# A change to a kernel

A Trainium2 kernel in Tile. Each change is traced through the code before it is run; then its result is given, and at the end why.

## The inputs

The reference program's inputs, by name, type and shape:

~~~text
x: float32 [32, 64, 512]
cond_2048: float32 [32, 512]
L0_cond_W_ih: float32 [512, 1536]
L0_cond_W_hh: float32 [512, 1536]
L0_cond_b_ih: float32 [1536]
L0_cond_b_hh: float32 [1536]
L0_attn_gamma: float32 [512]
L0_attn_Wq: float32 [512, 2048]
L0_attn_Wkv: float32 [512, 256]
L0_attn_Wo: float32 [2048, 512]
L0_cond2_coupling: float32 [512, 512]
L0_cond2_bias: float32 [512]
L0_ffn_w_gate: float32 [1408, 512]
L0_ffn_w_up: float32 [1408, 512]
L0_ffn_w_down: float32 [512, 1408]
L0_ffn_up_reorder_index: int32 [512]
L0_ffn_down_reorder_index: int32 [1408]
~~~

## The kernel

This version passes the check below. Parts that the changes do not touch are left out, as marked.

~~~python
import heapq
import itertools
from contextlib import ExitStack
import concourse.bass as bass
import concourse.tile as tile
from concourse import mybir
from concourse._compat import with_exitstack
F16 = mybir.dt.float16
F32 = mybir.dt.float32
BF16 = mybir.dt.bfloat16
I32 = mybir.dt.int32
AF = mybir.ActivationFunctionType
ALU = mybir.AluOpType
AX = mybir.AxisListType
PSUM = bass.MemoryType.PSUM
DRAM = bass.MemoryType.DRAM
P = 128
NB = 32
TB = 8
NT = NB * TB
D = 512
KC = D // P
H = 16
FF = 1408
FC = FF // P
WS = 256.0
IWS = 1.0 / WS
DT, EPS_F, ALPHA, BETA, CLAMP = 0.01, 0.08, 0.7, 0.8, 20.0
EXPO = 0x7F800000
FLOOR8 = 2.0**-6
ROUND8 = 1.5 * 2.0**20
class Plan:
    LAG = {"PE": 200.0, "V": 145.0, "S": 170.0, "G": 160.0, "SY": 0.0}
    OWN = {"PE": 0.0, "V": 130.0, "S": 145.0, "G": 105.0, "SY": 0.0}
    GROUP = 260.0
    TURNS = 8
    def __init__(self, tc):
        self.tc, self.ops, self.wr, self.rd, self.psum = tc, [], {}, {}, {}
        self.masks = {}
        self.group = None
    def region(self, ap):
        dims, size = ap.ap, ap.nbytes() // ap.size()
        key = (ap.tensor.name, ap.offset, dims, size)
        if key not in self.masks:
# ... lines 45 to 61 left out
    def touch(self, i, ap, wr, pre):
# ... lines 63 to 85 left out
        else:
            readers.setdefault(r, []).append(i)
    def add(self, eng, cost, call, out, ins, late=0.0, more=()):
        g = self.group
        if eng == "PE" and g and self.ops and self.ops[-1] is g and g["eng"] == "PE" and g["out"] == out.tensor.name \
# ... lines 91 to 104 left out
        op["pre"].discard(i)
    def place(self, pre, post, key):
        ops = self.ops
        wait = [len(p) for p in pre]
        ready, begin = [0.0] * len(ops), [0.0] * len(ops)
        soon = {e: [] for e in self.LAG}
# ... lines 111 to 116 left out
        for _ in ops:
# ... lines 118 to 131 left out
    def order(self):
# ... lines 133 to 135 left out
        for i in reversed(range(n)):
            o = ops[i]
            tail[i] += o["cost"]
            for j in o["pre"]:
                q = ops[j]
                lag = q["late"] + (self.OWN if q["eng"] == o["eng"] else self.LAG)[q["eng"]]
                pre[i].append((j, lag))
                post[j].append((i, lag))
                tail[j] = max(tail[j], tail[i] + lag)
        key, best = [-t for t in tail], None
        for _ in range(self.TURNS):
            end, begin, done = self.place(pre, post, key)
            if best is None or end < best[0]:
                best = end, begin, done
            key = [-(begin[i] + ops[i]["cost"]) for i in range(n)]
            back, begin, _ = self.place(post, pre, key)
            key = [-(begin[i] + ops[i]["cost"]) for i in range(n)]
        for o, t in zip(ops, best[1]):
            o["t"] = t
        return best[2]
    def run(self):
        with self.tc.manual_schedule():
            for i in self.order():
                for fn, a, kw in self.ops[i]["calls"]:
                    fn(*a, **kw)
class Space:
    def __init__(self, tile):
        self.base, self.pos, self.tags = tile, 0, {}
    def view(self, at, shape, dt):
        size = 2 if dt in (F16, BF16) else 4
        n = 1
        for d in shape[1:]:
            n *= d
        v = (self.base if dt == F32 else self.base.bitcast(dt))[:shape[0], at // size:at // size + n]
        names = "abcdef"[:len(shape) - 1]
        return v.rearrange(f"p ({' '.join(names)}) -> p {' '.join(names)}", **dict(zip(names, shape[1:]))), n * size
    def tile(self, shape, dt, name, tag=None, bufs=1):
        if tag is None or tag not in self.tags:
            at = []
            for _ in range(bufs):
                at.append(self.pos)
                self.pos += -(-self.view(0, shape, dt)[1] // 32) * 32
            assert self.pos <= 4 * self.base.shape[1], (name, self.pos)
            if tag is None:
                return self.view(at[0], shape, dt)[0]
            self.tags[tag] = [0, at, self.pos - at[-1]]
        t = self.tags[tag]
        t[0] += 1
        v, n = self.view(t[1][t[0] % len(t[1])], shape, dt)
        assert n <= t[2], name
        return v
class Engine:
    def __init__(self, plan, key, real):
        self.plan, self.key, self.real = plan, key, real
    def __getattr__(self, name):
        fn, key, plan = getattr(self.real, name), self.key, self.plan
        def call(out, *args, **kw):
            more = [kw["accum_out"]] if "accum_out" in kw else []
            ins = [getattr(a, "ap", a) if isinstance(a, bass.IndirectOffsetOnAxis) else a
                   for a in (*args, *(v for k, v in kw.items() if k != "accum_out"))]
            ins = [a for a in ins if isinstance(a, bass.AP)]
            n = out.size() // out.shape[0]
            late = 0.0
            if key == "PE":
                cost = max(25.0, 0.4375 * n)
                if ins[0].dtype == F32:
                    cost = max(213.0, 4 * cost)
                    cost = 4 * 0.4375 * max(n, 128)
            elif key == "V":
                n = max(n, ins[0].size() // ins[0].shape[0]) if ins else n
                sb = out.space != PSUM and all(a.space != PSUM for a in ins)
                cost = 68.0 + n * (6.5 if name == "reciprocal" else
                                   0.52 if sb and name in ("tensor_scalar", "tensor_copy", "memset") else 1.04)
                if any(a.size() == a.shape[0] for a in ins[1:]):
                    cost += 61.0
            elif key == "S":
                cost = (51.0 if ins[0].space == PSUM else 94.0) + 0.833 * n + (93.0 if len(ins) > 1 else 0.0)
            elif key == "G":
                if "dma" in name:
                    cost, late = 1040.0, 3000.0
                else:
                    cost = 148.0 + n * (2.1 if name == "tensor_tensor" else 0.94)
            else:
                cost, late = 560.0, 1600.0 + out.nbytes() / 150.0
            plan.add(key, cost, (fn, (out, *args), kw), out, ins, late, more)
        return call
@with_exitstack
def fused(ctx: ExitStack, tc: tile.TileContext, x, cond, wih, whh, bih, bhh, gamma,
# ... lines 224 to 226 left out
    V, S, G, PE, SY = (Engine(plan, k, e) for k, e in (
        ("V", nc.vector), ("S", nc.scalar), ("G", nc.gpsimd), ("PE", nc.tensor), ("SY", nc.sync)))
    NBLK = T // TB
    a_half = 0.5 * DT
    kS = a_half * IWS
    sb = ctx.enter_context(tc.tile_pool(name="sb", bufs=1))
    dram = ctx.enter_context(tc.tile_pool(name="dram", bufs=1, space=DRAM))
    psum = ctx.enter_context(tc.tile_pool(name="psum", bufs=1, space=PSUM))
    def block(name, size):
        return sb.tile([P, size // 4], F32, name=name)
    per = Space(block("per", 15 * 1024 + 128))
    keep = Space(block("keep", 28 * 1024))
    b_in, b_rec, b_att, b_mix = block("in", 32 * 1024 + 1024), block("rec", 33 * 1024 + 768), \
        block("att", 53 * 1024 + 256), block("mix", 45 * 1024 - 512)
    s_in, s_wo = Space(b_in), Space(b_in)
    s_rec, s_ffw = Space(b_rec), Space(b_rec)
    s_st, s_att = Space(b_att), Space(b_att)
    pa, pb = Space(b_mix), Space(b_mix)
    banks = [Space(psum.tile([P, 512], F32, name=f"bank{j}")) for j in range(8)]
    def psb_tile(j, shape=(P, 512), dt=F32):
        return banks[j].view(0, shape, dt)[0]
    nb, nbanks = [0], [2]
    def bank(shape=(P, 512), dt=F32):
        nb[0] += 1
        return psb_tile((6, 7, 5)[nb[0] % nbanks[0]], shape, dt)
    id32 = per.tile([P, P], F32, name="id32")
    id16 = per.tile([P, P], F16, name="id16")
    avg = per.tile([P, P], F32, name="avg")
    ones = per.tile([P, P], F32, name="ones")
    nhalf = per.tile([P, 2], F32, name="nhalf")
    cos_s = per.tile([P, T], F32, name="cos_s")
    sin_s = per.tile([P, T], F32, name="sin_s")
    mrow = per.tile([TB, P], BF16, name="mrow")
    mcol = per.tile([TB, 8, TB], BF16, name="mcol")
    gam = per.tile([P, KC], F32, name="gam")
    gam_s = per.tile([P, KC], F32, name="gam_s")
    def constants():
        SY.dma_start(id32, ident)
        S.copy(id16, id32)
        V.memset(avg, 1.0 / D)
        V.memset(ones, 1.0)
# ... lines 268 to 270 left out
        for dst, src, tag in ((mrow, rows, "mr"), (mcol.rearrange("p j t -> p (j t)"), mask, "mc")):
            st = s_st.tile([TB, P], F32, tag=tag, name=tag, bufs=1)
            sv = st[:, :src.shape[1]]
            SY.dma_start(sv, src)
            V.tensor_copy(dst, sv)
        SY.dma_start(gam, gamma)
        V.tensor_scalar(gam_s, gam, WS, None, ALU.mult)
    xn_d = [dram.tile([P, 2, KC, NT], F16, name=f"xn_d{n}") for n in range(NBLK)]
    x1_d = [dram.tile([P, KC, NT], F32, name=f"x1_d{n}") for n in range(NBLK)]
    v_d = [dram.tile([NT, 2, P], F16, name=f"v_d{n}") for n in range(NBLK)]
    wq_d = [dram.tile([P, KC, 2, P], F16, name=f"wq_d{h}") for h in range(H)]
    wgu_d = dram.tile([P, KC, 2, FF], F16, name="wgu_d")
    wdn_d = dram.tile([P, FC, D], F16, name="wdn_d")
    wo_d = [dram.tile([P, 2, D], F16, name=f"wo_d{h}") for h in range(H)]
    wsc = per.tile([P, 3, FC], F32, name="wsc")
    wsd = per.tile([P, KC], F32, name="wsd")
    umask = per.tile([P, KC], F32, name="umask")
    wkv_s = per.tile([P, KC, 2, 2 * P], F16, name="wkv_s")
    cpl = per.tile([P, KC, 2, D], F16, name="cpl")
    def split_w(dst, src, width, scale):
        for c0 in range(0, width, 1024):
            w = min(1024, width - c0)
            st = s_st.tile([P, 1024], F32, tag="wst", name="wst", bufs=6)
            SY.dma_start(st[:, :w], src[:, c0:c0 + w])
            hi, lo = dst[:, 0, c0:c0 + w], dst[:, 1, c0:c0 + w]
            S.activation(hi, st[:, :w], AF.Copy, scale=scale)
            V.scalar_tensor_tensor(lo, st[:, :w], scale, hi, ALU.mult, ALU.subtract)
    def quant(y, tmp, dst, e1, e2):
        V.tensor_scalar(tmp.bitcast(I32), y.bitcast(I32), EXPO, None, ALU.bitwise_and)
        V.tensor_scalar(tmp, tmp, FLOOR8, ROUND8, ALU.max, ALU.mult)
        e1.tensor_tensor(y, y, tmp, ALU.add)
        e2.tensor_tensor(dst, y, tmp, ALU.subtract)
    wih_s = s_in.tile([P, KC, 2, 3 * D], F16, name="wih_s")
    whh_s = s_rec.tile([P, KC, 2, 3 * D], F16, name="whh_s")
    brow = s_st.tile([1, 4, D], F32, name="brow")
    SY.dma_start(brow[:, 0:3, :], bih.rearrange("(o g d) -> o g d", o=1, g=3))
    SY.dma_start(brow[:, 3, :], bhh.rearrange("(o g d) -> o g d", o=1, g=3)[:, 2, :])
    brow2 = s_st.tile([1, 2, D], F32, name="brow2")
    SY.dma_start(brow2, bhh.rearrange("(o g d) -> o g d", o=1, g=3)[:, 0:2, :])
    V.tensor_tensor(brow[:, 0:2, :], brow[:, 0:2, :], brow2, ALU.add)
    bhl = pa.tile([2, 4, D], F16, name="bhl")
    blo = s_st.tile([1, 4, D], F16, name="blo")
# ... lines 313 to 315 left out
    one2 = s_rec.tile([2, P], F16, name="one2")
    V.memset(one2, 1.0)
    h0 = s_rec.tile([P, KC, NB], F32, name="h0")
    SY.dma_start(h0, cond.rearrange("(k p) b -> p k b", p=P))
    def load_x(n):
        xt = s_in.tile([P, KC, NT], F32, tag="xt", name="xt", bufs=1)
        SY.dma_start(xt, x[:, n * TB:(n + 1) * TB, :].rearrange("(k p) t b -> p k (t b)", p=P))
        xs = s_in.tile([P, KC, 2, NT], F16, tag="xs", name="xs", bufs=1)
        for k in range(KC):
            S.copy(xs[:, k, 0, :], xt[:, k, :])
            G.tensor_tensor(xs[:, k, 1, :], xt[:, k, :], xs[:, k, 0, :], ALU.subtract)
        return xs
    ST = 2 * NB
    def gates_in(q, xs):
        t0 = (q % 4) * ST
        pr = psb_tile(q % 2, (P, KC, 2, 2, NB))
        pz = psb_tile(2 + q % 2, (P, KC, 2, 2, NB))
        pn = psb_tile(5, (P, KC, ST))
        for g, out in ((0, lambda m: pr[:, m, :, 0, :]), (2, lambda m: pn[:, m, :]), (1, lambda m: pz[:, m, :, 0, :])):
            for m in range(KC):
                c = (g * KC + m) * P
                PE.matmul(out(m), bhl[:, g, m * P:(m + 1) * P], one2[:, :ST],
                          start=(m == 0), stop=False, skip_group_check=True)
                for k in range(KC):
                    for i, (wl, xl) in enumerate(((0, 0), (1, 0), (0, 1))):
                        PE.matmul(out(m), wih_s[:, k, wl, c:c + P], xs[:, k, xl, t0:t0 + ST],
                                  start=False, stop=(m == KC - 1 and k == KC - 1 and i == 2), skip_group_check=True)
        gn = s_rec.tile([P, KC, ST], F32, tag="gn", name="gn", bufs=2)
        S.copy(gn, pn)
        return pr, pz, gn
    def rec_mm(out, w, mbase, hh, part, start=False):
        for m in range(KC):
            c = (mbase + m) * P
            for k in range(KC):
                if part == 0:
                    PE.matmul(out(m)[:, 1, :], w[:, k, 1, c:c + P], hh[:, k, 0, :],
                              start=(start and m == 0 and k == 0), stop=False, skip_group_check=True)
                else:
                    PE.matmul(out(m), w[:, k, 0, c:c + P], hh[:, k, :, :],
                              start=False, stop=(m == KC - 1 and k == KC - 1), skip_group_check=True)
    def gru_step(gates, hprev, hh, hs, i):
        def t4(tag, bufs=1):
            return s_rec.tile([P, KC, NB], F32, tag=tag, name=tag, bufs=bufs)
# ... lines 359 to 361 left out
        def rr(m):
            return pr[:, m, j, :, :]
        def zz(m):
            return pz[:, m, j, :, :]
        def nn_(m):
            return pn[:, m, :, :]
# ... lines 368 to 376 left out
        tr = t4("g_tr")
        r = t4("g_r")
        V.tensor_reduce(r, pr[:, :, j, :, :].rearrange("p m h b -> p m b h"), AX.X, ALU.add)
        S.activation(tr, r, AF.Tanh, scale=0.5 * IWS)
# ... lines 381 to 385 left out
        S.activation(nn, hn, AF.Tanh, scale=IWS)
# ... lines 387 to 389 left out
        S.activation(tz, z, AF.Tanh, scale=0.5 * IWS)
# ... lines 391 to 394 left out
        hh2 = s_rec.tile([P, KC, 2, NB], F16, tag="hh", name="hh", bufs=2)
# ... lines 396 to 400 left out
    def norm(n, hs):
        h2 = hs.rearrange("p k t b -> p k (t b)")
        def t1(tag):
            return pa.tile([P, NT], F32, tag=tag, name=tag, bufs=1)
        s = t1("l_s")
        G.tensor_tensor(s, h2[:, 0, :], h2[:, 1, :], ALU.add)
        G.tensor_tensor(s, s, h2[:, 2, :], ALU.add)
        G.tensor_tensor(s, s, h2[:, 3, :], ALU.add)
        pm = bank((P, 2, NT))
        PE.matmul(pm[:, 0, :], avg, s, start=True, stop=True)
        xc = pa.tile([P, KC, NT], F32, tag="l_xc", name="l_xc", bufs=1)
        for k in range(KC):
            V.tensor_tensor(xc[:, k, :], h2[:, k, :], pm[:, 0, :], ALU.subtract)
        s = t1("l_s")
        S.activation(s, xc[:, 0, :], AF.Square)
        for k in range(1, KC):
            sq = t1("l_sq")
            S.activation(sq, xc[:, k, :], AF.Square)
            G.tensor_tensor(s, s, sq, ALU.add)
        pv = bank((P, 2))
        for j in range(2):
            PE.matmul(pv[:, j:j + 1], s[:, j * P:(j + 1) * P], avg[:, 0:1], start=True, stop=True)
        va = pa.tile([P, 2], F32, tag="l_v", name="l_v", bufs=1)
        V.tensor_scalar(va, pv, 1e-5, None, ALU.add)
        G.tensor_tensor(va, va, nhalf, ALU.pow)
        pb_ = bank((P, NT))
        for j in range(2):
            PE.matmul(pb_[:, j * P:(j + 1) * P], va[:, j:j + 1].broadcast_to([P, P]), id32, start=True, stop=True)
        xn = pa.tile([P, 2, KC, NT], F16, tag="xn", name="xn", bufs=1)
        for k in range(KC):
            V.tensor_tensor(xc[:, k, :], xc[:, k, :], pb_, ALU.mult)
            src = xc[:, k, :].rearrange("p (t b) -> p b t", b=NB)
            hi = xn[:, 0, k, :].rearrange("p (b t) -> p b t", b=NB)
            lo = xn[:, 1, k, :].rearrange("p (b t) -> p b t", b=NB)
            S.copy(hi, src)
            G.tensor_tensor(lo, src, hi, ALU.subtract)
        SY.dma_start(xn_d[n], xn)
    def ffn_prep(pp):
        d32 = didx.bitcast(I32)
        dix = pp.tile([P, FC, 2], I32, name="dix")
        G.dma_start(dix, d32.rearrange("(c p w) -> p c w", p=P, w=2))
        ddx = pp.tile([P, FC, 2], I32, name="ddx")
# ... lines 443 to 445 left out
        uix = pp.tile([P, KC, 2], I32, name="uix")
        G.dma_start(uix, uidx.bitcast(I32).rearrange("(c p w) -> p c w", p=P, w=2))
        uf = pp.tile([P, KC], F32, name="uf")
        V.tensor_copy(uf, uix[:, :, 0])
        io = pp.tile([P, D], F32, tag="tm", name="io", bufs=2)
        G.iota(io, [[1, D]], base=0, channel_multiplier=0, allow_small_or_imprecise_dtypes=True)
        oh = s_st.tile([P, KC, D], F16, tag="wst", name="oh")
        for c in range(KC):
            V.tensor_scalar(oh[:, c, :], io, uf[:, c:c + 1], None, ALU.is_equal)
        one16 = pp.tile([P, P], F16, name="one16")
# ... lines 456 to 459 left out
        cnt = pp.tile([P, D], F32, name="cnt")
        V.tensor_copy(cnt, pc)
        msk = pp.tile([P, D], F32, name="msk")
# ... lines 463 to 470 left out
        for c in range(FC):
            for s, w in enumerate((wg, wu)):
                wt = pp.tile([P, D], F32, tag="wt", name="wt", bufs=2)
                G.indirect_dma_start(wt, None, w, bass.IndirectOffsetOnAxis(ap=ddx[:, c, 0:1], axis=0))
                tm = pp.tile([P, D], F32, tag="tm", name="tm", bufs=2)
                G.tensor_tensor(tm, wt, msk, ALU.mult)
                am = pp.tile([P, 1], F32, tag="am", name="am", bufs=4)
                V.tensor_reduce(am, tm, AX.X, ALU.max, apply_absolute_value=True)
                V.tensor_scalar(wsc[:, s, c:c + 1], am, 1.0 / (448.0 * 448.0), None, ALU.mult)
                rc = pp.tile([P, 1], F32, tag="rc", name="rc", bufs=4)
# ... lines 481 to 484 left out
                q16 = pp.tile([P, D], F16, tag="q16", name="q16", bufs=1)
# ... lines 486 to 489 left out
                wr = pp.tile([P, KC, P], F16, tag="wr", name="wr", bufs=1)
# ... lines 491 to 493 left out
        def wd_tile(c):
            wd = pp.tile([P, D], F32, tag="wt", name="wd", bufs=2)
            G.indirect_dma_start(wd, None, wdt, bass.IndirectOffsetOnAxis(ap=dix[:, c, 0:1], axis=0))
            return wd
        mx = pp.tile([P, D], F32, tag="tm", name="mx", bufs=2)
        mn = pp.tile([P, D], F32, tag="tm", name="mn", bufs=2)
# ... lines 500 to 506 left out
        pt = bank((P, KC, P))
        for k in range(KC):
            PE.transpose(pt[:, k, :], mx[:, k * P:(k + 1) * P], id32)
        am = pp.tile([P, KC], F32, name="amd")
        V.tensor_reduce(am, pt, AX.X, ALU.max)
        V.tensor_scalar(wsd, am, 1.0 / (448.0 * 448.0), None, ALU.mult)
        rc = pp.tile([P, KC], F32, name="rcd")
        V.reciprocal(rc, am)
        V.tensor_scalar(rc, rc, 448.0, None, ALU.mult)
        dg = pp.tile([P, KC, P], F32, tag="wt", name="dgd", bufs=2)
# ... lines 517 to 523 left out
        for c in range(FC):
            y = wd_tile(c)
            G.tensor_tensor(y, y, rcb, ALU.mult)
            tm = pp.tile([P, D], F32, tag="tm", name="tm", bufs=2)
            q16 = pp.tile([P, D], F16, tag="q16", name="q16", bufs=1)
            quant(y, tm, q16, G, G)
            SY.dma_start(wdn_d[:, c, :], q16)
            yield
        V.tensor_tensor(wsc[:, 1, :], wsc[:, 1, :], wsc[:, 0, :], ALU.mult)
        V.tensor_scalar(wsc[:, 2, :], wsc[:, 0, :], 0.5, None, ALU.mult)
        V.tensor_scalar(wsc[:, 1, :], wsc[:, 1, :], 0.5, None, ALU.mult)
    kk = keep.tile([P, 2, NB, T], F16, name="kk")
    vv = keep.tile([P, NB, 2, P], F16, name="vv")
    at2 = [keep.tile([P, 8, 2, 64], F16, name=f"at{j}") for j in range(2)]
    for a in (kk, vv, *at2):
        G.memset(a, 0.0)
    qo = s_att.tile([P, NB, 2, P], F16, name="qo")
    wo_s = s_wo.tile([P, H, 2, D], F16, name="wo_s")
    def bc_t(tab, n, m):
        return tab[:, n * TB:(n + 1) * TB].unsqueeze(1).broadcast_to([P, m, TB])
    def mm3(ps, wT, xn):
        for k in range(KC):
            for q, (wl, xl) in enumerate(((0, 0), (0, 1), (1, 0))):
                PE.matmul(ps, wT(k, wl), xn[:, xl, k, :],
                          start=(k == 0 and q == 0), stop=(k == KC - 1 and q == 2))
    def rotate(n, ps, m, hi, lo):
        r = m * NB
        p3 = ps.rearrange("p (r t) -> p r t", t=TB)
        sw = s_att.tile([P, 2 * NB, TB], F32, tag="sw", name="sw", bufs=2)[:, 0:r]
        S.copy(sw[0:64], p3[64:128])
        S.copy(sw[64:128], p3[0:64])
        t1 = s_att.tile([P, 2 * NB, TB], F32, tag="t1", name="t1", bufs=2)[:, 0:r]
        V.tensor_tensor(t1, p3, bc_t(cos_s, n, r), ALU.mult)
        G.tensor_tensor(sw, sw, bc_t(sin_s, n, r), ALU.mult)
        G.tensor_tensor(t1, t1, sw, ALU.add)
        t4 = t1.rearrange("p (m b) t -> p m b t", m=m)
        S.copy(hi, t4)
        V.tensor_tensor(lo, t4, hi, ALU.subtract)
    def attn_head(n):
        j0, jn = n * TB, (n + 1) * TB
        xn = s_att.tile([P, 2, KC, NT], F16, tag="xnb", name="xnb", bufs=1)
        SY.dma_start(xn, xn_d[n])
        pk = bank((P, NT))
        mm3(pk, lambda k, l: wkv_s[:, k, l, 0:P], xn)
        rotate(n, pk, 1, *(kk[:, l:l + 1, :, j0:jn] for l in range(2)))
        for g in range(2):
            pv = bank((P, P))
            for k in range(KC):
                for q, (xl, wl) in enumerate(((0, 0), (0, 1), (1, 0))):
                    PE.matmul(pv, xn[:, xl, k, g * P:(g + 1) * P], wkv_s[:, k, wl, P:2 * P],
                              start=(k == 0 and q == 0), stop=(k == KC - 1 and q == 2))
            vt = s_att.tile([P, 2, P], F16, tag="vt", name="vt", bufs=2)
            S.activation(vt[:, 0, :], pv, AF.Copy, scale=IWS)
            V.scalar_tensor_tensor(vt[:, 1, :], pv, IWS, vt[:, 0, :], ALU.mult, ALU.subtract)
            SY.dma_start(v_d[n][g * P:(g + 1) * P], vt)
        for dup in (0, 64):
            SY.dma_start(vv[dup + j0:dup + jn], v_d[n].rearrange("(b t) l d -> t b l d", t=TB))
        yield
        for h2 in range(H // 2):
            ps = bank((P, 2, NT))
            for j in range(2):
                wqh = s_att.tile([P, KC, 2, P], F16, tag="wqh", name="wqh", bufs=4)
                SY.dma_start(wqh, wq_d[2 * h2 + j])
                mm3(ps[:, j, :], lambda k, l: wqh[:, k, l, :], xn)
            rotate(n, ps.rearrange("p m t -> p (m t)"), 2,
                   *(qo[:, :, l, 2 * h2 * TB:2 * (h2 + 1) * TB].rearrange("p b (m t) -> p m b t", m=2)
                     for l in range(2)))
            yield
        for g in range(4):
            at = at2[g % 2]
            ps = bank((P, 8, 64))
            PE.matmul(ps[:, :, j0:jn], mrow, mcol, start=True, stop=False, skip_group_check=True)
            for j in range(8):
                b = g * 8 + j
                for q, (ql, kl) in enumerate(((0, 0), (0, 1), (1, 0))):
                    PE.matmul(ps[:, j, 0:jn], qo[:, b, ql, :], kk[:, kl, b, 0:jn],
                              start=False, stop=(j == 7 and q == 2), skip_group_check=True)
            s = s_att.tile([P, 8, 64], F32, tag="sm", name="sm", bufs=2)
            sv = s[:, :, 0:jn]
            mx = s_att.tile([P, 8], F32, tag="mx", name="mx", bufs=2)
            V.tensor_reduce(mx, ps[:, :, 0:jn], AX.X, ALU.max)
            V.tensor_scalar(mx, mx, -P ** -0.5, None, ALU.mult)
            sm = s_att.tile([P, 8], F32, tag="ss", name="ss", bufs=2)
            for j in range(8):
                S.activation(sv[:, j], ps[:, j, 0:jn], AF.Exp, bias=mx[:, j:j + 1], scale=P ** -0.5,
                             accum_out=sm[:, j:j + 1])
            V.reciprocal(sm, sm)
            G.tensor_tensor(sv, sv, sm.unsqueeze(2).broadcast_to([P, 8, jn]), ALU.mult)
            S.copy(at[:, :, 0, 0:jn], sv)
            V.tensor_tensor(at[:, :, 1, 0:jn], sv, at[:, :, 0, 0:jn], ALU.subtract)
            pt = bank((P, 8, P), F16)
            for j in range(8):
                PE.transpose(pt[:, j, :], at[:, j, :, :].rearrange("p l c -> p (l c)"), id16)
            aT = s_att.tile([P, 8, P], F16, tag="aT", name="aT", bufs=2)
            S.copy(aT, pt)
            for j4 in range(2):
                po = bank((P, 4, P))
                for j in range(4):
                    b = g * 8 + j4 * 4 + j
                    for l in range(2):
                        PE.matmul(po[:, j, :], vv[:, b, l, :], aT[:, j4 * 4 + j, :], start=(l == 0), stop=(l == 1))
                b0 = g * 8 + j4 * 4
                S.copy(qo[:, b0:b0 + 4, 0, :], po)
                V.tensor_tensor(qo[:, b0:b0 + 4, 1, :], po, qo[:, b0:b0 + 4, 0, :], ALU.subtract)
            yield
    def attn_out(n):
        j0, jn = n * TB, (n + 1) * TB
        x1 = s_att.tile([P, KC, TB, NB], F32, tag="x1", name="x1", bufs=2)
        SY.dma_start(x1, x[:, j0:jn, :].rearrange("(k p) t b -> p k t b", p=P))
        for hf in range(2):
            po = psb_tile(1 + hf, (P, KC, 4, NB))
            t0 = 4 * hf
            for h in range(H):
                for m in range(KC):
                    for q, (wl, ol) in enumerate(((0, 0), (0, 1), (1, 0))):
                        PE.matmul(po[:, m], wo_s[:, h, wl, m * P:(m + 1) * P],
                                  qo[:, :, ol, h * TB + t0:h * TB + t0 + 4].rearrange("p b t -> p t b"), start=(h == 0 and m == 0 and q == 0),
                                  stop=(h == H - 1 and m == KC - 1 and q == 2), skip_group_check=True)
            xh = x1[:, :, t0:t0 + 4, :]
            V.scalar_tensor_tensor(xh, po, IWS, xh, ALU.mult, ALU.add)
            SY.dma_start(x1_d[n][:, :, t0 * NB:(t0 + 4) * NB], xh.rearrange("p m t b -> p m (t b)"))
            for m in range(KC):
                S.activation(xh[:, m], xh[:, m], AF.Identity, bias=bsc[:, m:m + 1], scale=a_half)
        return x1
    xs = load_x(0)
    for k in range(KC):
        split_w(wih_s[:, k], wih[k * P:(k + 1) * P, :], 3 * D, WS)
# ... lines 651 to 655 left out
    hh = s_rec.tile([P, KC, 2, NB], F16, tag="hh", name="hh", bufs=2)
    V.tensor_copy(hh[:, :, 0, :], h0)
    V.tensor_tensor(hh[:, :, 1, :], h0, hh[:, :, 0, :], ALU.subtract)
    for k in range(KC):
        split_w(wkv_s[:, k], wkv[k * P:(k + 1) * P, :], 2 * P, gam_s[:, k:k + 1])
        split_w(cpl[:, k], coup[k * P:(k + 1) * P, :], D, WS)
    bsc = per.tile([P, KC], F32, name="bsc")
    SY.dma_start(bsc, fbias)
    V.tensor_scalar(bsc, bsc, -ALPHA / BETA, a_half, ALU.add, ALU.mult)
    first = attn_head(0)
    def wq_prep():
        for k in range(KC):
            for g in range(H // 4):
                st = s_st.tile([P, 4, P], F32, tag="wst", name="wst")
                SY.dma_start(st, wq[k * P:(k + 1) * P, g * 512:(g + 1) * 512].rearrange("p (h c) -> p h c", h=4))
                sp = s_st.tile([P, 4, 2, P], F16, tag="wsp", name="wsp", bufs=2)
                S.activation(sp[:, :, 0, :], st, AF.Copy, scale=gam_s[:, k:k + 1])
                V.scalar_tensor_tensor(sp[:, :, 1, :], st, gam_s[:, k:k + 1], sp[:, :, 0, :], ALU.mult, ALU.subtract)
                for h in range(4):
                    SY.dma_start(wq_d[4 * g + h][:, k], sp[:, h])
            yield
    def wo_prep():
        for h in range(H):
            st = pa.tile([P, D], F32, tag="wt", name="st")
            SY.dma_start(st, wo[h * P:(h + 1) * P, :])
            sp = pa.tile([P, 2, D], F16, tag="tm", name="sp")
            S.activation(sp[:, 0, :], st, AF.Copy, scale=WS)
            V.scalar_tensor_tensor(sp[:, 1, :], st, WS, sp[:, 0, :], ALU.mult, ALU.subtract)
            SY.dma_start(wo_d[h], sp)
            if h % 2:
                yield
    bulk = itertools.chain(wq_prep(), ffn_prep(pa), wo_prep())
    for n in range(NBLK):
        hs = pa.tile([P, KC, TB, NB], F32, tag="hs", name="hs", bufs=2)
        for i in range(TB):
            hprev, hh = gru_step(gates[i // 2 % 2], hprev, hh, hs, i)
            if i % 2 == 1:
                q = 4 * n + i // 2 + 2
                if q % 4 == 0 and q // 4 < NBLK:
                    xs = load_x(q // 4)
                if q // 4 < NBLK:
                    gates[q % 2] = gates_in(q, xs)
            if n > 0 and i % 2 == 0:
                next(first, None)
        norm(n, hs)
        for _ in range(4 if n < NBLK - 1 else 100):
            next(bulk, None)
    nbanks[0] = 3
    for _ in first:
        pass
    for h in range(0, H):
        SY.dma_start(wo_s[:, h], wo_d[h])
    wgu = s_ffw.tile([P, KC, 2, FF], F16, name="wgu")
    wdn = s_ffw.tile([P, FC, D], F16, name="wdn")
    q1 = pb.tile([P, KC, NB], F32, name="q0")
    SY.dma_start(q1, cond.rearrange("(k p) b -> p k b", p=P))
    pi = pb.tile([P, KC, NB], F32, tag="f_pi", name="pi0", bufs=2)
    V.tensor_scalar(pi, q1, -ALPHA / BETA, a_half, ALU.add, ALU.mult)
    PLO, PHI = a_half * (-CLAMP - ALPHA / BETA), a_half * (CLAMP - ALPHA / BETA)
    A_, c_ = a_half * a_half * EPS_F, a_half * EPS_F * BETA
# ... lines 716 to 723 left out
    def fhn_step(q1, pi, drv, dst):
        def t4(tag, bufs=1):
            return pb.tile([P, KC, NB], F32, tag=tag, name=tag, bufs=bufs)
        def stt(out, a, k, b, op1=ALU.add):
            V.scalar_tensor_tensor(out, a, k, b, ALU.mult, op1)
        def couple(q):
            tt = pb.tile([P, KC, 2, NB], F16, tag="f_tt", name="f_tt", bufs=2)
            S.activation(tt[:, :, 0, :], q, AF.Tanh)
            th = t4("f_th")
            S.activation(th, q, AF.Tanh)
            V.tensor_tensor(tt[:, :, 1, :], th, tt[:, :, 0, :], ALU.subtract)
            nev[0] += 1
            ps = psb_tile(0, (P, KC, 2, NB))
            rec_mm(lambda m: ps[:, m, :, :], cpl, 0, tt, 0, start=True)
            rec_mm(lambda m: ps[:, m, :, :], cpl, 0, tt, 1)
            return ps
        def local(q, f):
            s, v = t4("f_s"), t4("f_v")
            S.activation(s, q, AF.Square, scale=(f / 3.0) ** 0.5)
            V.scalar_tensor_tensor(v, s, -f, q, ALU.add, ALU.mult)
            return v
        def finish(ps, base, k, tag):
            q = t4(tag)
            stt(q, ps[:, :, 1, :], k, base)
            stt(q, ps[:, :, 0, :], k, q)
            return q
        w, r1, r2, r3, m, f, g = (t4(x) for x in ("f_w", "f_r1", "f_r2", "f_r3", "f_m", "f_f", "f_g"))
        u1, u2 = t4("f_u"), t4("f_u2")
        ps = couple(q1)
# ... lines 753 to 757 left out
        S.activation(u1, pi, AF.Copy, scale=c_)
# ... lines 759 to 765 left out
        S.activation(u2, pi, AF.Copy, scale=g0_)
        stt(g, q1, g1_, u2)
        q2 = finish(ps, b, kS, "f_q2")
        ps = couple(q2)
        v = local(q2, a_half)
        b = t4("f_b")
        G.tensor_tensor(b, r2, v, ALU.subtract)
        stt(r3, q2, -2.0 * A_, r3)
        stt(f, q2, 1.0 + 2.0 * c_ * A_, f)
        stt(g, q2, g2_, g)
        q3 = finish(ps, b, kS, "f_q3")
        ps = couple(q3)
        v = local(q3, 2.0 * a_half)
        b = t4("f_b")
        G.tensor_tensor(b, r3, v, ALU.subtract)
        stt(f, q3, 2.0 - 2.0 * A_, f)
        stt(g, q3, g3_, g)
        q4 = finish(ps, b, 2.0 * kS, "f_q4")
        ps = couple(q4)
        v = local(q4, a_half / 3.0)
        b = t4("f_b")
        G.tensor_tensor(f, f, q4, ALU.add)
        stt(b, f, 1.0 / 3.0, v, ALU.subtract)
        qn = finish(ps, b, kS / 3.0, "f_q2")
        V.tensor_scalar(dst, qn, CLAMP, -CLAMP, ALU.min, ALU.max)
        pn = t4("f_pi", 2)
        stt(g, q4, g4_, g)
        V.tensor_scalar(pn, g, PHI, PLO, ALU.min, ALU.max)
        return dst, pn
    FT = 4 * NB
    def row_max(src, tag):
        m1 = pb.tile([P, FT], F32, tag="m1", name="m1", bufs=1)
        V.tensor_reduce(m1, src.rearrange("p c t -> p t c"), AX.X, ALU.max, apply_absolute_value=True)
        pt = fbank((P, P))
        PE.transpose(pt, m1, id32)
        am = pb.tile([P, 2], F32, tag="am", name="am", bufs=2)
        V.tensor_reduce(am[:, 0:1], pt, AX.X, ALU.max)
        V.reciprocal(am[:, 1:2], am[:, 0:1])
        V.tensor_scalar(am[:, 1:2], am[:, 1:2], 448.0, None, ALU.mult)
        pb_ = fbank((P, 2, FT))
        for j in range(2):
            PE.matmul(pb_[:, j, :], am[:, j:j + 1].broadcast_to([P, P]), id32, start=True, stop=True)
        ab = pb.tile([P, 2, FT], F32, tag=f"ab{tag}", name="ab", bufs=1)
        S.copy(ab, pb_)
        return ab[:, 0, :], ab[:, 1, :]
    nf = [0]
    def fbank(shape):
        nf[0] += 1
        return psb_tile(3 + nf[0] % 2, shape)
    def ffn_tile(i, qt):
        n, o = i // 2, (i % 2) * FT
        key = n + 1 + 0.5 * (i % 2)
        x1 = pb.tile([P, KC, FT], F32, tag="x1c", name="x1c", bufs=1)
        SY.dma_start(x1, x1_d[n][:, :, o:o + FT])
        qm = pb.tile([P, KC, FT], F32, tag="tmq", name="qm", bufs=1)
        for k in range(KC):
            S.activation(qm[:, k, :], qt[:, k, :], AF.Copy, scale=umask[:, k:k + 1])
        ab, rc = row_max(qm, "x")
        qx = pb.tile([P, KC, FT], F16, tag="qx", name="qx", bufs=1)
        y = pb.tile([P, KC, FT], F32, tag="qy", name="qy", bufs=1)
        G.tensor_tensor(y, qt, rc.unsqueeze(1).broadcast_to([P, KC, FT]), ALU.mult)
        tm = pb.tile([P, KC, FT], F32, tag="tmq", name="tmq", bufs=1)
        quant(y, tm, qx, V, G)
        tt = pb.tile([P, FC, FT], F32, tag="tt", name="tt", bufs=1)
        for c0 in range(0, FC, 2):
            nc_ = min(2, FC - c0)
            ps = fbank((P, 2, 2, FT))
            for c in range(c0, c0 + nc_):
                for s in range(2):
                    for k in range(KC):
                        PE.matmul(ps[:, c - c0, s, :], wgu[:, k, s, c * P:(c + 1) * P], qx[:, k, :],
                                  start=(k == 0), stop=(k == KC - 1))
            g = pb.tile([P, 2, FT], F32, tag="g", name="g", bufs=2)
            V.tensor_tensor(g[:, 0:nc_], ps[:, 0:nc_, 0, :], ab.unsqueeze(1).broadcast_to([P, nc_, FT]), ALU.mult)
            th = pb.tile([P, 2, FT], F32, tag="th", name="th", bufs=1)
            for c in range(c0, c0 + nc_):
                S.activation(th[:, c - c0], g[:, c - c0], AF.Tanh, scale=wsc[:, 2, c:c + 1])
            V.scalar_tensor_tensor(g[:, 0:nc_], th[:, 0:nc_], 1.0, g[:, 0:nc_], ALU.add, ALU.mult)
            u = pb.tile([P, 2, FT], F32, tag="u", name="u", bufs=2)
            for c in range(c0, c0 + nc_):
                S.activation(u[:, c - c0], ps[:, c - c0, 1, :], AF.Copy, scale=wsc[:, 1, c:c + 1])
            G.tensor_tensor(tt[:, c0:c0 + nc_], u[:, 0:nc_], g[:, 0:nc_], ALU.mult)
        at_, rc = row_max(tt, "t")
        G.tensor_tensor(at_, at_, ab, ALU.mult)
        tq = pb.tile([P, FC, FT], F16, tag="tq", name="tq", bufs=1)
        for c0 in range(0, FC, 4):
            c1 = min(FC, c0 + 4)
            y = tt[:, c0:c1, :]
            V.tensor_tensor(y, y, rc.unsqueeze(1).broadcast_to([P, c1 - c0, FT]), ALU.mult)
            tm = pb.tile([P, KC, FT], F32, tag="tmq", name="tmq", bufs=1)
            quant(y, tm[:, 0:c1 - c0, :], tq[:, c0:c1, :], V, G)
        ps = fbank((P, KC, FT))
        for m in range(KC):
            for c in range(FC):
                PE.matmul(ps[:, m, :], wdn[:, c, m * P:(m + 1) * P], tq[:, c, :], start=(c == 0), stop=(c == FC - 1))
            y = pb.tile([P, FT], F32, tag="yo", name="yo", bufs=2)
            V.scalar_tensor_tensor(y, ps[:, m, :], wsd[:, m:m + 1], at_, ALU.mult, ALU.mult)
            G.tensor_tensor(x1[:, m, :], y, x1[:, m, :], ALU.add)
        SY.dma_start(out[:, i * FT:(i + 1) * FT].rearrange("(k p) t -> p k t", p=P), x1)
    dr = attn_out(0)
    SY.dma_start(wgu, wgu_d)
    SY.dma_start(wdn, wdn_d)
    done = []
    for n in range(NBLK):
        cur, trc = dr, []
        for i in range(TB):
            if i % 4 == 0:
                trc.append(pb.tile([P, KC, 4, NB], F32, tag="trc", name="trc", bufs=4))
            q1, pi = fhn_step(q1, pi, cur[:, :, i, :], trc[-1][:, :, i % 4, :])
        if n + 1 < NBLK:
            for _ in attn_head(n + 1):
                pass
            dr = attn_out(n + 1)
        for j, tr in enumerate(done):
            ffn_tile(2 * (n - 1) + j, tr.rearrange("p k t b -> p k (t b)"))
        done = trc
    for j, tr in enumerate(done):
        ffn_tile(2 * (NBLK - 1) + j, tr.rearrange("p k t b -> p k (t b)"))
    plan.run()
_NAMES = ["x", "cond_2048", "L0_cond_W_ih", "L0_cond_W_hh", "L0_cond_b_ih", "L0_cond_b_hh", "L0_attn_gamma",
          "L0_attn_Wq", "L0_attn_Wkv", "L0_attn_Wo", "L0_cond2_coupling", "L0_cond2_bias", "L0_ffn_w_gate",
          "L0_ffn_w_up", "L0_ffn_w_down", "L0_ffn_up_reorder_index", "L0_ffn_down_reorder_index"]
def layouts(inputs, T=64):
# ... lines 889 to 901 left out
    ang = (np.arange(T, dtype=f)[None, :] * freq[:, None]).astype(f)
    a["cos"] = (np.concatenate([np.cos(ang), np.cos(ang)]) * f(IWS)).astype(f)
    a["sin"] = (np.concatenate([-np.sin(ang), np.sin(ang)]) * f(IWS)).astype(f)
    row, col = np.arange(TB)[:, None], np.arange(64)[None, :] % TB
    a["rows"] = (np.arange(P)[None, :] % TB == row).astype(f)
    a["mask"] = np.where(col > row, f(-3e38), f(0)).astype(f)
    a["ident"] = np.eye(P, dtype=f)
    return a
def program(arrays, T=64):
    import concourse.bacc as bacc
    nc = bacc.Bacc("TRN2", target_bir_lowering=False, num_devices=1)
    named, args = {}, []
    for name, v in arrays.items():
        named[f"in_{name}_dram"] = v
        args.append(nc.dram_tensor(f"in_{name}_dram", v.shape, mybir.dt.from_np(v.dtype), kind="ExternalInput").ap())
    args.append(nc.dram_tensor("out_0_dram", (D, T * NB), F32, kind="ExternalOutput").ap())
    with tile.TileContext(nc, schedule_with_timeline_sim=True) as tc:
        fused(tc, *args, T=T)
    return nc, named
def kernel(**inputs):
    import numpy as np
    from concourse.bass_utils import run_bass_kernel_spmd
    nc, named = program(layouts(inputs))
    r = run_bass_kernel_spmd(nc, [named], core_ids=[0])
    got = r.results[0]["out_0_dram"]
    return np.ascontiguousarray(got.reshape(D, 64, NB).transpose(2, 1, 0))
~~~

## The check

Each version is built for the chip and then run in the instruction-level simulator with its race detector on. The run must end, and the outputs must be finite and agree with the reference within bounds. A version can fail by a data race, a semaphore race, a deadlock, NaN or inf, wrong values, a read of memory that it has not written, or a refusal by the build. The simulator fills memory that was never written with NaN and refuses most reads of bytes that still belong to an earlier tile. Tile gives a tile its slot at its first write; tiles of one tag take their slots in the order in which the code first writes them, while other ready work may be reordered; a deadlock over slots is found when the kernel is built. The race detector takes semaphore waits and drains, with what follows from them, as order. Queue order serves between TensorE's matmuls and transposes, except in the row-tile case below; on another engine it does not order a compute instruction's write after an earlier compute instruction's read, whatever the distance. It also counts as data races, when nothing orders them, two engines on one PSUM bank and 32-partition quadrant, reads included; two matmuls from different row tiles of one tiling mode into one bank and quadrant; and two Pool instructions in which different Q7 cores both read or both write the same 16 partitions, the cores being counted from each operand's start partition. A wait on an engine's compute instruction covers its earlier compute instructions. Most reads of SBUF or PSUM bytes last written under another tensor's name are refused, padding included.

## Change 1, to the kernel above

~~~diff
--- before.py
+++ after.py
@@ -169,6 +169,8 @@
         v = (self.base if dt == F32 else self.base.bitcast(dt))[:shape[0], at // size:at // size + n]
         names = "abcdef"[:len(shape) - 1]
         return v.rearrange(f"p ({' '.join(names)}) -> p {' '.join(names)}", **dict(zip(names, shape[1:]))), n * size
+    def over(self, tag, shape, dt):
+        return self.view(self.tags[tag][1][0], shape, dt)[0]
     def tile(self, shape, dt, name, tag=None, bufs=1):
         if tag is None or tag not in self.tags:
             at = []
@@ -234,10 +236,10 @@
     psum = ctx.enter_context(tc.tile_pool(name="psum", bufs=1, space=PSUM))
     def block(name, size):
         return sb.tile([P, size // 4], F32, name=name)
-    per = Space(block("per", 15 * 1024 + 128))
+    per = Space(block("per", 15 * 1024))
     keep = Space(block("keep", 28 * 1024))
-    b_in, b_rec, b_att, b_mix = block("in", 32 * 1024 + 1024), block("rec", 33 * 1024 + 768), \
-        block("att", 53 * 1024 + 256), block("mix", 45 * 1024 - 512)
+    b_in, b_rec, b_att, b_mix = block("in", 32 * 1024), block("rec", 33 * 1024), \
+        block("att", 58 * 1024 + 256), block("mix", 41 * 1024 + 512)
     s_in, s_wo = Space(b_in), Space(b_in)
     s_rec, s_ffw = Space(b_rec), Space(b_rec)
     s_st, s_att = Space(b_att), Space(b_att)
@@ -245,10 +247,11 @@
     banks = [Space(psum.tile([P, 512], F32, name=f"bank{j}")) for j in range(8)]
     def psb_tile(j, shape=(P, 512), dt=F32):
         return banks[j].view(0, shape, dt)[0]
-    nb, nbanks = [0], [2]
     def bank(shape=(P, 512), dt=F32):
-        nb[0] += 1
-        return psb_tile((6, 7, 5)[nb[0] % nbanks[0]], shape, dt)
+        return psb_tile(6, shape, dt)
+    ring, turn = [7], itertools.count()
+    def abank(shape, dt=F32):
+        return psb_tile(ring[next(turn) % len(ring)], shape, dt)
     id32 = per.tile([P, P], F32, name="id32")
     id16 = per.tile([P, P], F16, name="id16")
     avg = per.tile([P, P], F32, name="avg")
@@ -559,15 +562,17 @@
         t4 = t1.rearrange("p (m b) t -> p m b t", m=m)
         S.copy(hi, t4)
         V.tensor_tensor(lo, t4, hi, ALU.subtract)
-    def attn_head(n):
+    drive = []
+    FT = 4 * NB
+    def attention(n):
         j0, jn = n * TB, (n + 1) * TB
         xn = s_att.tile([P, 2, KC, NT], F16, tag="xnb", name="xnb", bufs=1)
         SY.dma_start(xn, xn_d[n])
-        pk = bank((P, NT))
+        pk = abank((P, NT))
         mm3(pk, lambda k, l: wkv_s[:, k, l, 0:P], xn)
         rotate(n, pk, 1, *(kk[:, l:l + 1, :, j0:jn] for l in range(2)))
         for g in range(2):
-            pv = bank((P, P))
+            pv = abank((P, P))
             for k in range(KC):
                 for q, (xl, wl) in enumerate(((0, 0), (0, 1), (1, 0))):
                     PE.matmul(pv, xn[:, xl, k, g * P:(g + 1) * P], wkv_s[:, k, wl, P:2 * P],
@@ -580,18 +585,19 @@
             SY.dma_start(vv[dup + j0:dup + jn], v_d[n].rearrange("(b t) l d -> t b l d", t=TB))
         yield
         for h2 in range(H // 2):
-            ps = bank((P, 2, NT))
+            ps = abank((P, 2, NT))
             for j in range(2):
-                wqh = s_att.tile([P, KC, 2, P], F16, tag="wqh", name="wqh", bufs=4)
+                wqh = s_att.tile([P, KC, 2, P], F16, tag="wqh", name="wqh", bufs=3)
                 SY.dma_start(wqh, wq_d[2 * h2 + j])
                 mm3(ps[:, j, :], lambda k, l: wqh[:, k, l, :], xn)
             rotate(n, ps.rearrange("p m t -> p (m t)"), 2,
                    *(qo[:, :, l, 2 * h2 * TB:2 * (h2 + 1) * TB].rearrange("p b (m t) -> p m b t", m=2)
                      for l in range(2)))
             yield
-        for g in range(4):
+        def values(g):
             at = at2[g % 2]
-            ps = bank((P, 8, 64))
+            ao = s_att.tile([P, 8, 2, P], F16, tag="ao", name="ao", bufs=2)
+            ps = abank((P, 8, 64))
             PE.matmul(ps[:, :, j0:jn], mrow, mcol, start=True, stop=False, skip_group_check=True)
             for j in range(8):
                 b = g * 8 + j
@@ -611,40 +617,49 @@
             G.tensor_tensor(sv, sv, sm.unsqueeze(2).broadcast_to([P, 8, jn]), ALU.mult)
             S.copy(at[:, :, 0, 0:jn], sv)
             V.tensor_tensor(at[:, :, 1, 0:jn], sv, at[:, :, 0, 0:jn], ALU.subtract)
-            pt = bank((P, 8, P), F16)
+            pt = abank((P, 8, P), F16)
             for j in range(8):
                 PE.transpose(pt[:, j, :], at[:, j, :, :].rearrange("p l c -> p (l c)"), id16)
-            aT = s_att.tile([P, 8, P], F16, tag="aT", name="aT", bufs=2)
-            S.copy(aT, pt)
-            for j4 in range(2):
-                po = bank((P, 4, P))
+            aTs = [s_att.tile([P, 4, P], F16, tag="aT", name="aT", bufs=3) for _ in range(2)]
+            for j4, aT in enumerate(aTs):
+                S.copy(aT, pt[:, j4 * 4:j4 * 4 + 4, :])
+            for j4, aT in enumerate(aTs):
+                po = abank((P, 4, P))
                 for j in range(4):
                     b = g * 8 + j4 * 4 + j
                     for l in range(2):
-                        PE.matmul(po[:, j, :], vv[:, b, l, :], aT[:, j4 * 4 + j, :], start=(l == 0), stop=(l == 1))
-                b0 = g * 8 + j4 * 4
-                S.copy(qo[:, b0:b0 + 4, 0, :], po)
-                V.tensor_tensor(qo[:, b0:b0 + 4, 1, :], po, qo[:, b0:b0 + 4, 0, :], ALU.subtract)
-            yield
-    def attn_out(n):
-        j0, jn = n * TB, (n + 1) * TB
-        x1 = s_att.tile([P, KC, TB, NB], F32, tag="x1", name="x1", bufs=2)
-        SY.dma_start(x1, x[:, j0:jn, :].rearrange("(k p) t b -> p k t b", p=P))
-        for hf in range(2):
-            po = psb_tile(1 + hf, (P, KC, 4, NB))
-            t0 = 4 * hf
+                        PE.matmul(po[:, j, :], vv[:, b, l, :], aT[:, j, :], start=(l == 0), stop=(l == 1))
+                b0 = j4 * 4
+                S.copy(ao[:, b0:b0 + 4, 0, :], po)
+                V.tensor_tensor(ao[:, b0:b0 + 4, 1, :], po, ao[:, b0:b0 + 4, 0, :], ALU.subtract)
+            return ao
+        def project(g, ao):
+            po = psb_tile(1 + g % 2, (P, KC, TB, 8))
             for h in range(H):
                 for m in range(KC):
                     for q, (wl, ol) in enumerate(((0, 0), (0, 1), (1, 0))):
                         PE.matmul(po[:, m], wo_s[:, h, wl, m * P:(m + 1) * P],
-                                  qo[:, :, ol, h * TB + t0:h * TB + t0 + 4].rearrange("p b t -> p t b"), start=(h == 0 and m == 0 and q == 0),
+                                  ao[:, :, ol, h * TB:(h + 1) * TB].rearrange("p b t -> p t b"),
+                                  start=(h == 0 and m == 0 and q == 0),
                                   stop=(h == H - 1 and m == KC - 1 and q == 2), skip_group_check=True)
-            xh = x1[:, :, t0:t0 + 4, :]
-            V.scalar_tensor_tensor(xh, po, IWS, xh, ALU.mult, ALU.add)
-            SY.dma_start(x1_d[n][:, :, t0 * NB:(t0 + 4) * NB], xh.rearrange("p m t b -> p m (t b)"))
+            xg = x1.rearrange("p k t b -> p (k t) b")[:, :, g * 8:(g + 1) * 8]
+            V.scalar_tensor_tensor(xg, po.rearrange("p k t b -> p (k t) b"), IWS, xg, ALU.mult, ALU.add)
+        aos = [values(0)]
+        yield
+        aos.append(values(1))
+        yield
+        x1 = s_att.tile([P, KC, TB, NB], F32, tag="x1", name="x1", bufs=2)
+        SY.dma_start(x1, x[:, j0:jn, :].rearrange("(k p) t b -> p k t b", p=P))
+        for g in range(4):
+            project(g, aos[g])
+            if g < 2:
+                aos.append(values(g + 2))
+        for hf in range(2):
+            xh = x1[:, :, 4 * hf:4 * hf + 4, :].rearrange("p m t b -> p m (t b)")
+            SY.dma_start(x1_d[n][:, :, hf * FT:(hf + 1) * FT], xh)
             for m in range(KC):
                 S.activation(xh[:, m], xh[:, m], AF.Identity, bias=bsc[:, m:m + 1], scale=a_half)
-        return x1
+        drive.append(x1)
     xs = load_x(0)
     for k in range(KC):
         split_w(wih_s[:, k], wih[k * P:(k + 1) * P, :], 3 * D, WS)
@@ -662,7 +677,7 @@
     bsc = per.tile([P, KC], F32, name="bsc")
     SY.dma_start(bsc, fbias)
     V.tensor_scalar(bsc, bsc, -ALPHA / BETA, a_half, ALU.add, ALU.mult)
-    first = attn_head(0)
+    first = attention(0)
     def wq_prep():
         for k in range(KC):
             for g in range(H // 4):
@@ -685,6 +700,7 @@
             if h % 2:
                 yield
     bulk = itertools.chain(wq_prep(), ffn_prep(pa), wo_prep())
+    npre = 0
     for n in range(NBLK):
         hs = pa.tile([P, KC, TB, NB], F32, tag="hs", name="hs", bufs=2)
         for i in range(TB):
@@ -695,16 +711,17 @@
                     xs = load_x(q // 4)
                 if q // 4 < NBLK:
                     gates[q % 2] = gates_in(q, xs)
-            if n > 0 and i % 2 == 0:
+            if n > 0 and i % 2 == 0 and npre < 11:
+                npre += 1
                 next(first, None)
         norm(n, hs)
-        for _ in range(4 if n < NBLK - 1 else 100):
+        for _ in range(5 if n < NBLK - 1 else 100):
             next(bulk, None)
-    nbanks[0] = 3
+    ring += [6, 5]
+    for h in range(0, H):
+        SY.dma_start(wo_s[:, h], wo_d[h])
     for _ in first:
         pass
-    for h in range(0, H):
-        SY.dma_start(wo_s[:, h], wo_d[h])
     wgu = s_ffw.tile([P, KC, 2, FF], F16, name="wgu")
     wdn = s_ffw.tile([P, FC, D], F16, name="wdn")
     q1 = pb.tile([P, KC, NB], F32, name="q0")
@@ -792,7 +809,6 @@
         stt(g, q4, g4_, g)
         V.tensor_scalar(pn, g, PHI, PLO, ALU.min, ALU.max)
         return dst, pn
-    FT = 4 * NB
     def row_max(src, tag):
         m1 = pb.tile([P, FT], F32, tag="m1", name="m1", bufs=1)
         V.tensor_reduce(m1, src.rearrange("p c t -> p t c"), AX.X, ALU.max, apply_absolute_value=True)
@@ -805,7 +821,7 @@
         pb_ = fbank((P, 2, FT))
         for j in range(2):
             PE.matmul(pb_[:, j, :], am[:, j:j + 1].broadcast_to([P, P]), id32, start=True, stop=True)
-        ab = pb.tile([P, 2, FT], F32, tag=f"ab{tag}", name="ab", bufs=1)
+        ab = pb.tile([P, 2, FT], F32, tag=f"ab{tag}", name="ab", bufs=2 if tag == "x" else 1)
         S.copy(ab, pb_)
         return ab[:, 0, :], ab[:, 1, :]
     nf = [0]
@@ -814,18 +830,16 @@
         return psb_tile(3 + nf[0] % 2, shape)
     def ffn_tile(i, qt):
         n, o = i // 2, (i % 2) * FT
-        key = n + 1 + 0.5 * (i % 2)
-        x1 = pb.tile([P, KC, FT], F32, tag="x1c", name="x1c", bufs=1)
-        SY.dma_start(x1, x1_d[n][:, :, o:o + FT])
-        qm = pb.tile([P, KC, FT], F32, tag="tmq", name="qm", bufs=1)
+        qm = pb.tile([P, KC, FT], F32, tag="tmx", name="qm", bufs=1)
         for k in range(KC):
             S.activation(qm[:, k, :], qt[:, k, :], AF.Copy, scale=umask[:, k:k + 1])
         ab, rc = row_max(qm, "x")
         qx = pb.tile([P, KC, FT], F16, tag="qx", name="qx", bufs=1)
         y = pb.tile([P, KC, FT], F32, tag="qy", name="qy", bufs=1)
         G.tensor_tensor(y, qt, rc.unsqueeze(1).broadcast_to([P, KC, FT]), ALU.mult)
-        tm = pb.tile([P, KC, FT], F32, tag="tmq", name="tmq", bufs=1)
+        tm = pb.tile([P, KC, FT], F32, tag="tmx", name="tmx", bufs=1)
         quant(y, tm, qx, V, G)
+        yield
         tt = pb.tile([P, FC, FT], F32, tag="tt", name="tt", bufs=1)
         for c0 in range(0, FC, 2):
             nc_ = min(2, FC - c0)
@@ -845,6 +859,7 @@
             for c in range(c0, c0 + nc_):
                 S.activation(u[:, c - c0], ps[:, c - c0, 1, :], AF.Copy, scale=wsc[:, 1, c:c + 1])
             G.tensor_tensor(tt[:, c0:c0 + nc_], u[:, 0:nc_], g[:, 0:nc_], ALU.mult)
+        yield
         at_, rc = row_max(tt, "t")
         G.tensor_tensor(at_, at_, ab, ALU.mult)
         tq = pb.tile([P, FC, FT], F16, tag="tq", name="tq", bufs=1)
@@ -852,8 +867,10 @@
             c1 = min(FC, c0 + 4)
             y = tt[:, c0:c1, :]
             V.tensor_tensor(y, y, rc.unsqueeze(1).broadcast_to([P, c1 - c0, FT]), ALU.mult)
-            tm = pb.tile([P, KC, FT], F32, tag="tmq", name="tmq", bufs=1)
+            tm = pb.over("u", [P, KC, FT], F32)
             quant(y, tm[:, 0:c1 - c0, :], tq[:, c0:c1, :], V, G)
+        x1 = pb.over("g", [P, KC, FT], F32)
+        SY.dma_start(x1, x1_d[n][:, :, o:o + FT])
         ps = fbank((P, KC, FT))
         for m in range(KC):
             for c in range(FC):
@@ -862,25 +879,35 @@
             V.scalar_tensor_tensor(y, ps[:, m, :], wsd[:, m:m + 1], at_, ALU.mult, ALU.mult)
             G.tensor_tensor(x1[:, m, :], y, x1[:, m, :], ALU.add)
         SY.dma_start(out[:, i * FT:(i + 1) * FT].rearrange("(k p) t -> p k t", p=P), x1)
-    dr = attn_out(0)
+    behind = []
+    def feed(i, tr):
+        tile_ = ffn_tile(i, tr.rearrange("p k t b -> p k (t b)"))
+        next(tile_)
+        for old in behind:
+            for _ in old:
+                pass
+        next(tile_)
+        behind[:] = [tile_]
     SY.dma_start(wgu, wgu_d)
     SY.dma_start(wdn, wdn_d)
     done = []
     for n in range(NBLK):
-        cur, trc = dr, []
+        cur, trc = drive[n], []
         for i in range(TB):
             if i % 4 == 0:
                 trc.append(pb.tile([P, KC, 4, NB], F32, tag="trc", name="trc", bufs=4))
             q1, pi = fhn_step(q1, pi, cur[:, :, i, :], trc[-1][:, :, i % 4, :])
         if n + 1 < NBLK:
-            for _ in attn_head(n + 1):
+            for _ in attention(n + 1):
                 pass
-            dr = attn_out(n + 1)
         for j, tr in enumerate(done):
-            ffn_tile(2 * (n - 1) + j, tr.rearrange("p k t b -> p k (t b)"))
+            feed(2 * (n - 1) + j, tr)
         done = trc
     for j, tr in enumerate(done):
-        ffn_tile(2 * (NBLK - 1) + j, tr.rearrange("p k t b -> p k (t b)"))
+        feed(2 * (NBLK - 1) + j, tr)
+    for tile_ in behind:
+        for _ in tile_:
+            pass
     plan.run()
 _NAMES = ["x", "cond_2048", "L0_cond_W_ih", "L0_cond_W_hh", "L0_cond_b_ih", "L0_cond_b_hh", "L0_attn_gamma",
           "L0_attn_Wq", "L0_attn_Wkv", "L0_attn_Wo", "L0_cond2_coupling", "L0_cond2_bias", "L0_ffn_w_gate",
~~~

### Trace

1. The diff, in order:
   - `Space.over` returns a view at a tag's first slot.
   - Block sizes change: per, in, rec and mix shrink; att grows.
   - `bank` becomes bank 6 only. `abank` cycles over `ring`, [7] and later [7, 6, 5].
   - `attn_head` and `attn_out` merge into the generator `attention`. wqh goes to 3 bufs, tag ao (2) is new, and aT becomes halves (3 bufs).
   - `project(g)` uses banks 1 and 2 per batch group. x1 goes to `drive`.
   - Phase 1 caps the attention turns at 11, draws 5 bulk turns per block, and loads wo_s before `first` is finished.
   - `ffn_tile` becomes a three-stage generator, with abx at 2 bufs, tag tmx, and overlays on tags u and g. `feed` pipelines the tiles.

2. Space, since every block sits near its limit.
   - per: 512+256+512+512+32+256+256+256+128+32+32+160+32+32+4096+8192+32 = 15328 of 15360.
   - in: wih_s 24576 + xt 4096 + xs 4096 = 32768, exact; wo_s is also 32768.
   - rec as s_ffw: 22528+11264 = 33792, exact.
   - att as s_att: qo 16384, sw 4096, t1 4096, xnb 4096, vt 1024, wqh 6144, ao 8192, sm 4096, mx and ss 128, aT 3072, x1 8192. The sum is 59520 of 59648.
   - mix as pb, printed tags: FHN tags with q0 10752, trc 8192, m1 512, am 64, abx 2048, abt 1024, tmx 2048, qx 1024, qy 2048, tt 5632, g 2048, th 1024, u 2048, tq 2816, yo 1024. The sum is 42304 of 42496.
   - The blocks total 15360+28672+32768+33792+59648+42496 = 212736. The Trainium skill's SBUF page gives about 208 KiB usable, so few bytes are spare.

3. The totals that cannot be formed are s_rec and pa. The printed s_rec part is 24576+256+512+2048+1024 = 28416, leaving room for ten 512-byte `t4` tags; `gru_step` is partly left out. The printed pa part is about 37.7 KiB-thousand bytes (37728) of 42496, and `ffn_prep` is partly left out. No overflow is shown, but some risk stays with unseen lines.

4. Does one bank, 6, clobber a live result? In `norm`, pm is read by the `xc` subtractions before pv is taken, pv is read into va before `pb_`, and each is traced in that order. In `ffn_prep`, pc is copied to cnt at once and pt is reduced before the next use. The remaining uses there are left out. Bank 7 in `attention`: pk is consumed by `rotate`, each pv by vt, and ps by `tensor_reduce` and the eight Exp calls before `pt`. Both `S.copy(aT, pt[:, j4 * 4:j4 * 4 + 4, :])` precede the first po; that loop split is what makes a one-bank ring safe. The ring turn to [7, 6, 5] comes after the last gates use of bank 5 in code order.

5. How far does `first` run in phase 1? It yields once after K and V, 8 times for h2, once after values(0) and once after values(1): 11. Turns at i = 0, 2, 4, 6 of n = 1, 2 give 8, and n = 3 gives 3 more; then `npre < 11` is false. So project and wo_s, which overlies wih_s, are not touched while gates still read wih_s. After the loop, `SY.dma_start(wo_s[:, h], wo_d[h])` is traced before `for _ in first`, and wo_d was completed by the bulk drain in the last block. This closes.

6. Can s_st writes spoil s_att data, both being views of b_att? At n = 0 five bulk turns run: four wq_prep yields, then the fifth enters `ffn_prep` and writes `oh` through tag wst. `attention(0)` first runs at n = 1, i = 0, later in code. The printed reader of the count copies pc to cnt ahead of the loops. Later bulk work uses pa. ao0 and ao1 therefore wait undisturbed through n = 4..7, and wq_d is complete before the first wqh load.

7. The ao slots: values(0) and values(1) fill both. Then project(0), values(2) into slot 0's data, project(1), values(3), project(2), project(3). Each project precedes the overwrite of its ao in code order. Every ao byte is written: two j4 halves of 4 batches, hi by `S.copy` and lo by V. aT takes two distinct slots of three per call.

8. Is project's arithmetic the same? `ao[:, :, ol, h * TB:(h + 1) * TB]` is [P, 8 b, 8 t], rearranged to t b; `po[:, m]` is [P, 8, 8], and po is 1 KiB in one bank. The first matmul has `start` true and clears the bank. Per the Trainium skill's PSUM page, later matmuls overwrite where the bit is clear and add where set, so m = 1..3 begin correctly. xg is [P, 32, 8] at columns g*8, matching b = g*8+j. All four groups are added before xh is stored to x1_d and scaled in place.

9. `drive[n]`: x1 has 2 slots. Iteration n reads drive[n] in its eight steps, then attention(n+1) writes the other slot. FT is now defined before any call uses it.

10. The FFN pipeline. Order for tiles 0 and 1: stage 1 of 0, stage 2 of 0, stage 1 of 1, stage 3 of 0, stage 2 of 1. Stage 1 of tile 1 writes tmx, qy, qx, m1, am and the other abx slot. Stage 3 of tile 0 needs tt, its own abx slot and abt; none is overwritten. qx of tile 0 was last read in its stage 2. abx with one buf would fail here; `bufs=2 if tag == "x" else 1` covers it. qt is read only in stage 1, so the four trc slots keep their old lifetimes.

11. Do the overlays fit? Tags u and g each hold two adjacent slots of 1024 bytes, so [P, 4, 128] F32 = 2048 bytes lies exactly inside. Both tags exist after stage 2. u is consumed by `G.tensor_tensor(tt...)` and g likewise before stage 3. The next stage 2 rewrites them after the output DMA in code order. Is that order kept, given differing shapes on the same bytes? `plan.add` receives every access and `region` keys masks by tensor name, offset and extents; both bodies are left out, but pa, pb and the slots of s_st and s_att already alias this way, and Tile tracks the one block tensor b_mix as well. The name under which the bytes are written stays the block's.

12. x1 in stage 3 is filled from x1_d[n], written by attention(n) earlier. The last tile is finished by the final `for tile_ in behind`, so all 16 outputs are stored. Operands: GpSimd touches only SBUF, and V takes one PSUM input.

13. Weighing. The riskiest new access is the g overlay used as x1; stage order and the adjacent slots close it, followed by ao held across phase 1, closed by the fifth bulk turn. No printed fault remains. The residual risk is a build refusal by s_rec, pa or unseen pb tags. The forecast is a pass.

Verdict before the run: it passes the check (chance of passing: 83 in 100).

### Result

The version passed the check.

## Why change 1 passed

A near version produced NaN or inf:

~~~text
NonfiniteError: bank7_76 has 1028 nan elements, 1.568603515625%
~~~

From that version to this one:

~~~diff
--- before.py
+++ after.py
@@ -621,7 +621,8 @@
             for j in range(8):
                 PE.transpose(pt[:, j, :], at[:, j, :, :].rearrange("p l c -> p (l c)"), id16)
-            for j4 in range(2):
-                aT = s_att.tile([P, 4, P], F16, tag="aT", name="aT", bufs=3)
+            aTs = [s_att.tile([P, 4, P], F16, tag="aT", name="aT", bufs=3) for _ in range(2)]
+            for j4, aT in enumerate(aTs):
                 S.copy(aT, pt[:, j4 * 4:j4 * 4 + 4, :])
+            for j4, aT in enumerate(aTs):
                 po = abank((P, 4, P))
                 for j in range(4):
~~~

The easiest place to break is `pt` in `values`. Until `ring += [6, 5]`, `ring` is `[7]`, so every `abank` call gives bank 7. `values(0)` and `values(1)` are traced in that phase.

`pt` is [P, 8, P] F16 and `po` is [P, 4, P] F32; each fills the 2 KiB bank. `aTs` holds two of the three aT slots, and both `S.copy(aT, pt[:, j4 * 4:j4 * 4 + 4, :])` calls are issued before the first `abank((P, 4, P))`. All of `pt` is therefore read before a product lands on it.

The near version ran copy, product, copy in one loop. The first `po` replaced the bank, and the second copy read its upper 1 KiB, the fp32 of `po[:, 2:4]`, as F16. Some of those bit patterns are NaN.

The message says bank 7. 1028 NaN at 1.5686% means 65536 elements, the size of one `pt` half read. `po` has that size too, so the faulting read is likely, not named. The rule comes from the code: what is issued later replaces the view, and dependency tracking keeps that order. The old kernel copied all of `pt` in one `S.copy(aT, pt)` before any `po`.

On a chip. No chip run of this version is shown, and a pass in the simulator leaves that open.

The trace in hindsight. Step 4 decided it: "that loop split is what makes a one-bank ring safe" is the very line in which the near version differs. Step 7's two distinct aT slots of three complete the reason, since both halves must be held at once. Step 13 ranks the g overlay and the held ao above it.



The pass settles step 3's open totals for s_rec and pa, and step 11's reliance on the left-out `add` and `region` for the overlays on tags u and g, as far as the simulator shows. Step 6 also leaned on the partly printed `ffn_prep`.

To carry over. When a change cuts a PSUM ring to one bank, check that every read of the old view is issued before the next view of that bank is written, above all when one whole copy is split into pieces inside a loop that also takes a bank.
